# A change to a kernel

A Trainium2 kernel in Tile for eight cores. Each change is traced through the code before it is run; then its result is given, and at the end why.

## The inputs

From the reference program:

~~~python
kernel_name = 'mk_xattn_ffn_d1_seqx_r2_272f84'
~~~

The reference program's inputs, by name, type and shape, before any split over the cores:

~~~text
x: bfloat16 [2, 1024, 2048]
ctx_4096: bfloat16 [2, 2048, 2048]
L0_xattn_x1_scale: bfloat16 [1]
L0_xattn_x1_zp: bfloat16 [1]
L0_xattn_x2_scale: bfloat16 [1]
L0_xattn_x2_zp: bfloat16 [1]
L0_ffn_W_base: bfloat16 [2048, 2048]
L0_ffn_b_base: bfloat16 [2048]
L0_ffn_W_router: bfloat16 [8, 2048]
L0_ffn_lora_A: bfloat16 [8, 16, 2048]
L0_ffn_lora_B: bfloat16 [8, 2048, 16]
~~~

## The kernel

This version passes the check below.

~~~python
import concourse.bass as bass
import concourse.tile as tile
from concourse import mybir
from concourse.masks import make_identity
from concourse.libnrt import PhysicalAddress, get_dma_mask_from_physical, logical_to_physical_core_id
BF = mybir.dt.bfloat16
FP16 = mybir.dt.float16
F32 = mybir.dt.float32
U32 = mybir.dt.uint32
OP = mybir.AluOpType
AF = mybir.ActivationFunctionType
ET = mybir.EngineType
def input_shard_spec():
    return {
        "x": ("core_a", ("core_b", "hbm"), None),
        "ctx_4096": ("core_a", None, None),
        "L0_ffn_lora_A": (None, None, ("core_a", "core_b", "hbm")),
        "L0_ffn_W_router": (None, ("core_a", "core_b", "hbm")),
    }
def kernel(tc, ins, outs):
    nc = tc.nc
    x = ins["x"][:].flatten_outer_dims()
    ctx = ins["ctx_4096"][:].flatten_outer_dims()
    W = ins["L0_ffn_W_base"][:]
    bvec = ins["L0_ffn_b_base"][:]
    Wr = ins["L0_ffn_W_router"][:]
    lA = ins["L0_ffn_lora_A"][:].rearrange("e r d -> (e r) d")
    lB = ins["L0_ffn_lora_B"][:]
    out = outs[0][:].flatten_outer_dims()
    outv = out.rearrange("(r t p) d -> t p r d", r=8, t=2)
    NK = 16
    groups = [list(range(8))]
    def after(a, b):
        tc.add_manual_dep(
            a.ins,
            b.ins.name,
            mybir.DependencyInfo(mybir.DependencyClass.Sync, mybir.DependencyReason.DATA),
            reason="order",
        )
    with (
        tc.sbuf_pool(name="big", bufs=1) as big,
        tc.sbuf_pool(name="sm", bufs=1) as sm,
        tc.psum_pool(name="ps", bufs=8) as psp,
        tc.manual_schedule(engines={ET.PE, ET.DVE, ET.Activation, ET.Pool, ET.SP}),
    ):
        xs = [sm.tile([128, 2048], BF, name=f"xs{t}") for t in range(2)]
        qs = sm.tile([128, 4], BF, name="qs")
        qn = ("L0_xattn_x1_scale", "L0_xattn_x2_scale", "L0_xattn_x1_zp", "L0_xattn_x2_zp")
        for i in range(2):
            nc.scalar.dma_start(out=qs[:, i : i + 1], in_=ins[qn[i]][:].partition_broadcast(128))
        for h in range(2):
            nc.sync.dma_start(out=xs[0][:, 1024 * h : 1024 * h + 1024], in_=x[0:128, 1024 * h : 1024 * h + 1024])
        for i in range(2, 4):
            nc.gpsimd.dma_start(out=qs[:, i : i + 1], in_=ins[qn[i]][:].partition_broadcast(128))
        ctxs = [big.tile([128, 2, 2048], BF, name=f"ctx{p}") for p in range(8)]
        ctx_loads = []
        def load_ctx(k):
            ctx_loads.append(nc.sync.dma_start(out=ctxs[k // 2][:, k % 2, :], in_=ctx[128 * k : 128 * k + 128, :]))
        load_ctx(0)
        load_ctx(1)
        nc.sync.dma_start(out=xs[1][:], in_=x[128:256, :])
        pid = nc.sync.partition_id()
        Wn = big.tile([128, 2, 2048], BF, name="Wn")
        for j in range(4):
            nc.sync.dma_start(
                out=Wn[64 * (j % 2) : 64 * (j % 2) + 64, j // 2, :],
                in_=W[bass.ds(pid * 64 + 512 * j, 64), :],
            )
        lBn = sm.tile([128, 2, 8, 16], BF, name="lBn")
        for j in range(4):
            nc.sync.dma_start(
                out=lBn[64 * (j % 2) : 64 * (j % 2) + 64, j // 2],
                in_=lB[:, bass.ds(pid * 64 + 512 * j, 64), :].rearrange("e o r -> o e r"),
            )
        lAn = sm.tile([128, 256], BF, name="lAn")
        nc.sync.dma_start(out=lAn[:], in_=lA)
        Wrn = sm.tile([8, 256], BF, name="Wrn")
        nc.sync.dma_start(out=Wrn[:], in_=Wr)
        for k in range(2, NK):
            load_ctx(k)
        bias = sm.tile([128, 2048], BF, name="bias")
        nc.sync.dma_start(out=bias[:], in_=bvec.partition_broadcast(128))
        identb = sm.tile([128, 128], BF, name="identb")
        ident16 = sm.tile([128, 128], FP16, name="ident16")
        iota8 = sm.tile([128, 8], F32, name="iota8")
        mhalf = sm.tile([128, 1], F32, name="mhalf")
        warm = sm.tile([128, 1], F32, name="warm")
        nc.gpsimd.memset(mhalf[:], -0.5)
        nc.scalar.activation(warm[:], mhalf[:], AF.Identity, bias=mhalf[:], scale=1.0)
        make_identity(nc, ident16[:])
        nc.gpsimd.tensor_copy(identb[:], ident16[:])
        for e in range(8):
            nc.gpsimd.memset(iota8[:, e : e + 1], float(e))
        sc = sm.tile([128, 4], F32, name="sc")
        inv = sm.tile([128, 2], F32, name="inv")
        zo = sm.tile([128, 2], F32, name="zo")
        nzo = sm.tile([128, 2], F32, name="nzo")
        s12 = sm.tile([128, 1], F32, name="s12")
        nsz = sm.tile([128, 1], F32, name="nsz")
        ssq = sm.tile([128, 1], F32, name="ssq")
        def scalars_a():
            nc.vector.tensor_copy(sc[:], qs[:])
            nc.vector.tensor_scalar(zo[:], qs[:, 2:4], 1024.0, None, OP.add)
            nc.vector.reciprocal(inv[:], sc[:, 0:2])
            nc.vector.tensor_tensor(ssq[:], sc[:, 0:1], sc[:, 0:1], OP.mult)
        def scalars_b():
            nc.vector.tensor_scalar(nzo[:], zo[:], -1.0, None, OP.mult)
            nc.vector.tensor_tensor(s12[:], sc[:, 0:1], sc[:, 1:2], OP.mult)
            nc.vector.tensor_tensor(nsz[:], s12[:], nzo[:, 1:2], OP.mult)
        xqT = [sm.tile([128, NK, 128], FP16, name=f"xqT{t}") for t in range(2)]
        x1 = [sm.tile([128, 2048], F32, name=f"x1_{t}") for t in range(2)]
        xq = [sm.tile([128, 2048], FP16, name=f"xq{t}") for t in range(2)]
        st = [sm.tile([128, 4, 6], F32, name=f"st{t}") for t in range(4)]
        mv = [sm.tile([128, 2], F32, name=f"mv{t}") for t in range(4)]
        ve = [sm.tile([128, 1], F32, name=f"ve{t}") for t in range(4)]
        rs = [sm.tile([128, 1], F32, name=f"rs{t}") for t in range(4)]
        nm = [sm.tile([128, 1], F32, name=f"nm{t}") for t in range(4)]
        B = [sm.tile([128, 1], F32, name=f"B{t}") for t in range(2)]
        def x_bn(t, c):
            nc.vector.bn_stats(st[t][:, c, :], xs[t][:, 512 * c : 512 * c + 512])
        def rstd(i):
            nc.vector.bn_aggr(mv[i][:], st[i][:])
            if i < 2:
                nc.vector.tensor_scalar(ve[i][:], mv[i][:, 1:2], 1e-5, ssq[:], OP.add, OP.mult)
            else:
                nc.vector.tensor_scalar(ve[i][:], mv[i][:, 1:2], 1e-5, None, OP.add)
            nc.gpsimd.tensor_tensor(rs[i][:], ve[i][:], mhalf[:], OP.pow)
        def x_b(t):
            nc.vector.scalar_tensor_tensor(B[t][:], mv[t][:, 0:1], rs[t][:], zo[:, 0:1], OP.mult, OP.subtract)
        def x_q1(t, h):
            sl = slice(1024 * h, 1024 * h + 1024)
            nc.vector.tensor_scalar(xq[t][:, sl], xs[t][:, sl], rs[t][:], B[t][:], OP.mult, OP.subtract)
        def x_q2(t, h):
            sl = slice(1024 * h, 1024 * h + 1024)
            nc.vector.tensor_scalar(xq[t][:, sl], xq[t][:, sl], 1024.0, 1279.0, OP.max, OP.min)
        def tr8(src, h):
            pt = psp.tile([128, 8, 128], FP16, name="ps", tag="ps")
            for kk in range(8):
                nc.tensor.transpose(pt[:, kk, :], src[:, 1024 * h + 128 * kk : 1024 * h + 128 * kk + 128], ident16[:])
            return pt
        def x_ev(t, h, pt, eng):
            dst = xqT[t][:, 8 * h : 8 * h + 8, :]
            if eng == "v":
                nc.vector.tensor_scalar(dst, pt[:], nzo[:, 0:1], None, OP.add)
            else:
                nc.scalar.activation(dst, pt[:], AF.Identity, bias=nzo[:, 0:1], scale=1.0)
        rsum = [sm.tile([128, 1], F32, name=f"rsum{t}") for t in range(2)]
        corr = [sm.tile([128, 1], F32, name=f"corr{t}") for t in range(2)]
        def xc_rowsum(t):
            nc.scalar.activation(
                x1[t][:].bitcast(FP16)[:, 0:2048], xq[t][:], AF.Identity, bias=nzo[:, 0:1], scale=1.0, accum_out=rsum[t][:]
            )
        def xc_add(t):
            nc.vector.tensor_tensor(corr[t][:], rsum[t][:], nsz[:], OP.mult)
            nc.vector.tensor_scalar(x1[t][:], xs[t][:], corr[t][:], None, OP.add)
        WTm = big.tile([128, 4, 17, 64], BF, name="WTm")
        ATm = sm.tile([128, 2, 136], BF, name="ATm")
        WTa = [big.tile([128, 8, 17 * 64], BF, name=f"WTa{j}") for j in range(4)]
        ATa = sm.tile([128, 8, 2 * 136], BF, name="ATa")
        def prep_w():
            for g in range(4):
                pt = psp.tile([128, 4, 4, 64], BF, name="ps", tag="ps")
                ptv = pt[:].rearrange("p k j i -> p k (j i)")
                for kk in range(4):
                    for ob in range(2):
                        k = 4 * g + kk
                        nc.tensor.transpose(
                            ptv[:, kk, 128 * ob : 128 * ob + 128], Wn[:, ob, 128 * k : 128 * k + 128], identb[:]
                        )
                nc.scalar.copy(WTm[:, :, 4 * g : 4 * g + 4, :].rearrange("p j k i -> p k j i"), pt[:])
            pt = psp.tile([128, 1024], BF, name="ps", tag="ps")
            for ob in range(2):
                nc.tensor.transpose(
                    pt[:, 128 * ob : 128 * ob + 128], lBn[:, ob].rearrange("p e r -> p (e r)"), identb[:]
                )
            for kk in range(2):
                nc.tensor.transpose(pt[:, 256 + 128 * kk : 384 + 128 * kk], lAn[:, 128 * kk : 128 * kk + 128], identb[:])
                nc.tensor.transpose(
                    pt[:, 512 + 8 * kk : 520 + 8 * kk], Wrn[:, 128 * kk : 128 * kk + 128], identb[0:8, 0:8]
                )
            nc.scalar.copy(WTm[:, :, 16, :], pt[:, 0:256].rearrange("p (j i) -> p j i", j=4))
            nc.scalar.copy(ATm[:, :, 0:128], pt[:, 256:512].rearrange("p (k e) -> p k e", k=2))
            nc.scalar.copy(ATm[:, :, 128:136], pt[:, 512:528].rearrange("p (k e) -> p k e", k=2))
        def cq(k):
            src = ctxs[k // 2][:, k % 2, :]
            return src, src.bitcast(FP16)
        def cq1(k, eng):
            src, q = cq(k)
            if eng == "a":
                nc.scalar.activation(q, src, AF.Identity, bias=zo[:, 1:2], scale=inv[:, 1:2])
            elif eng == "p":
                nc.gpsimd.tensor_scalar(q, src, inv[:, 1:2], zo[:, 1:2], OP.mult, OP.add)
            else:
                nc.vector.tensor_scalar(q, src, inv[:, 1:2], zo[:, 1:2], OP.mult, OP.add)
        def cq2(k):
            _, q = cq(k)
            nc.vector.tensor_scalar(q, q, 1024.0, 1279.0, OP.max, OP.min)
        pat = [[], []]
        def mm(t, k, c):
            nc.tensor.matmul(
                pat[t][c][:],
                xqT[t][:, k, :],
                cq(k)[1][:, 512 * c : 512 * c + 512],
                start=(k == 0),
                stop=(k == NK - 1),
            )
        def attn(t, k):
            for c in range(4):
                if k == 0:
                    pat[t].append(psp.tile([128, 512], F32, name="ps", tag="ps"))
                mm(t, k, c)
        pw = psp.tile([128, 512], F32, name="ps", tag="ps")
        for i in range(10):
            nc.tensor.matmul(pw[:], xs[0][:, 1024:1152], xs[0][:, 1024:1536], start=True, stop=True)
        x_bn(0, 0)
        x_bn(0, 1)
        scalars_a()
        x_bn(0, 2)
        x_bn(0, 3)
        cq1(0, "a")
        rstd(0)
        scalars_b()
        cq1(1, "p")
        x_b(0)
        x_q1(0, 0)
        x_q1(0, 1)
        x_q2(0, 0)
        x_q2(0, 1)
        p00 = tr8(xq[0], 0)
        p01 = tr8(xq[0], 1)
        cq2(0)
        x_ev(0, 0, p00, "v")
        x_ev(0, 1, p01, "a")
        cq2(1)
        attn(0, 0)
        attn(0, 1)
        for c in range(4):
            x_bn(1, c)
        prep_w()
        rstd(1)
        cq1(2, "v")
        x_b(1)
        x_q1(1, 0)
        x_q1(1, 1)
        x_q2(1, 0)
        x_q2(1, 1)
        p10 = tr8(xq[1], 0)
        p11 = tr8(xq[1], 1)
        cq2(2)
        x_ev(1, 0, p10, "v")
        x_ev(1, 1, p11, "a")
        attn(1, 0)
        attn(1, 1)
        k1 = 2
        for k in range(2, 13):
            if k > 2:
                cq1(k, "a" if k in (5, 7, 10) else "v")
                cq2(k)
            if k == 7:
                xc_rowsum(0)
            if k == 9:
                xc_rowsum(1)
            if k == 10:
                xc_add(0)
            if k == 12:
                xc_add(1)
            attn(0, k)
            while k1 < 0.8 * (k + 1) - 0.4:
                attn(1, k1)
                k1 += 1
        with tc.collective(replica_groups=groups, shared_outs=[ATa[:], *[w[:] for w in WTa]], sems=5) as cc:
            for i, (dst, src) in enumerate(
                [(ATa[:], ATm[:].rearrange("p a b -> p (a b)"))]
                + [(WTa[j][:], WTm[:, j].rearrange("p k i -> p (k i)")) for j in range(4)]
            ):
                inc = cc.remote_dma_broadcast_einops(dst, src, remote_sem=cc.sems[i], repeat="R p f -> S p R f")
                if i == 0:
                    after(cc.last_trigger, ctx_loads[13])
                cc.wait_inc(cc.sems[i], inc, acquire=[dst])
        xfT = [sm.tile([128, NK, 128], FP16, name=f"xfT{t}", tag=f"xqT{t}") for t in range(2)]
        xf = [sm.tile([128, 2048], FP16, name=f"xf{t}", tag=f"xs{t}") for t in range(2)]
        hwT = [sm.tile([128, 128], BF, name=f"hwT{t}") for t in range(2)]
        def ln2_ev(t, c):
            sl = slice(512 * c, 512 * c + 512)
            nc.vector.scalar_tensor_tensor(x1[t][:, sl], pat[t][c][:], s12[:], x1[t][:, sl], OP.mult, OP.add)
            nc.vector.bn_stats(st[2 + t][:, c, :], x1[t][:, sl])
        def ln2_xf(t):
            rstd(2 + t)
            nc.vector.scalar_tensor_tensor(nm[2 + t][:], mv[2 + t][:, 0:1], -1.0, rs[2 + t][:], OP.mult, OP.mult)
            nc.vector.tensor_scalar(xf[t][:, 0:1024], x1[t][:, 0:1024], rs[2 + t][:], nm[2 + t][:], OP.mult, OP.add)
            nc.scalar.activation(
                xf[t][:, 1024:2048], x1[t][:, 1024:2048], AF.Identity, bias=nm[2 + t][:], scale=rs[2 + t][:]
            )
        def ln2_tr(t, h):
            pt = tr8(xf[t], h)
            if h == 0:
                nc.vector.tensor_copy(xfT[t][:, 0:8, :], pt[:])
            else:
                nc.scalar.copy(xfT[t][:, 8:16, :], pt[:])
        def addbias(t):
            nc.gpsimd.tensor_tensor(x1[t][:], x1[t][:], bias[:], OP.add)
        ph = [None, None]
        def lora_h(t):
            ph[t] = psp.tile([128, 136], F32, name="ps", tag="ps")
            for k in range(NK):
                nc.tensor.matmul(
                    ph[t][:],
                    xfT[t][:, k, :],
                    ATa[:, k // 2, 136 * (k % 2) : 136 * (k % 2) + 136],
                    start=(k == 0),
                    stop=(k == NK - 1),
                )
        def small(n, t, shape, dt=F32):
            return sm.tile(shape, dt, name=f"{n}_{t}")
        hw = [sm.tile([128, 8, 16], BF, name=f"hw{t}") for t in range(2)]
        def router(t):
            lg = small("lg", t, [128, 8])
            nc.vector.tensor_copy(lg[:], ph[t][:, 128:136])
            mx = small("mx", t, [128, 8])
            nc.vector.max(mx[:], lg[:])
            ix = small("ix", t, [128, 8], U32)
            d = small("d", t, [128, 1])
            nc.vector.tensor_tensor(d[:], mx[:, 1:2], mx[:, 0:1], OP.subtract)
            e = small("e", t, [128, 1])
            nc.scalar.activation(e[:], d[:], AF.Exp)
            nc.vector.max_index(ix[:], mx[:], lg[:])
            ixf = small("ixf", t, [128, 2])
            nc.vector.tensor_copy(ixf[:], ix[:, 0:2])
            den = small("den", t, [128, 1])
            nc.vector.tensor_scalar(den[:], e[:], 1.0, 0.5, OP.add, OP.mult)
            p0 = small("p0", t, [128, 1])
            nc.vector.reciprocal(p0[:], den[:])
            p1 = small("p1", t, [128, 1])
            nc.vector.tensor_tensor(p1[:], p0[:], e[:], OP.mult)
            w0 = small("w0", t, [128, 8])
            nc.vector.tensor_scalar(w0[:], iota8[:], ixf[:, 0:1], p0[:], OP.is_equal, OP.mult)
            w1 = small("w1", t, [128, 8])
            nc.vector.tensor_scalar(w1[:], iota8[:], ixf[:, 1:2], p1[:], OP.is_equal, OP.mult)
            w = small("ws", t, [128, 8])
            nc.vector.tensor_tensor(w[:], w0[:], w1[:], OP.add)
            nc.vector.tensor_tensor(
                hw[t][:],
                ph[t][:, 0:128].rearrange("p (e r) -> p e r", e=8),
                w[:].unsqueeze(2).to_broadcast([128, 8, 16]),
                OP.mult,
            )
        def hw_t(t):
            pt = psp.tile([128, 128], BF, name="ps", tag="ps")
            nc.tensor.transpose(pt[:], hw[t][:].rearrange("p e r -> p (e r)"), identb[:])
            nc.scalar.copy(hwT[t][:], pt[:])
        osb = [sm.tile([128, 2048], BF, name=f"osb{t}", tag=f"xq{t}") for t in range(2)]
        po = {}
        def ffn(p, ks):
            t, o, w = p
            if p not in po:
                po[p] = psp.tile([128, w], F32, name="ps", tag="ps")
            j, r = o // 512, (o % 512) // 64
            for k in ks:
                nc.tensor.matmul(
                    po[p][:],
                    hwT[t][:] if k == 16 else xfT[t][:, k, :],
                    WTa[j][:, r : r + w // 64, 64 * k : 64 * k + 64],
                    start=(k == 0),
                    stop=(k == 16),
                )
        def ffn_ev(p):
            t, o, w = p
            nc.vector.tensor_tensor(osb[t][:, o : o + w], po[p][:], x1[t][:, o : o + w], OP.add)
        order = [(0, 0, 512), (0, 512, 512), (1, 0, 512), (1, 512, 512), (0, 1024, 512), (1, 1024, 512), (0, 1536, 512)]
        order += [(1, 1536, 256), (1, 1792, 256)]
        flat = [c[:].rearrange("p a b -> p (a b)") for c in ctxs]
        recv = [f.rearrange("p (r f) -> p r f", r=8) for f in flat[:7]]
        recv += [flat[7][:, 2048 * h : 2048 * h + 2048].rearrange("p (r f) -> p r f", r=8) for h in range(2)]
        def send(cc, i):
            t, o, w = order[i]
            mine = osb[t][:, o : o + w]
            total = 3 * 16 + 4 * 8
            for arm in tc.SwitchCoreId([ET.Pool, ET.SP], n=256):
                rank = arm.logical % 8
                if rank:
                    dst = logical_to_physical_core_id(arm.logical - rank, arm.node_id_4)
                    mask = get_dma_mask_from_physical(arm.pa.phys, dst)
                    pd = PhysicalAddress.from_phys(dst, node_id=arm.node_id_4)
                    cc.remote_dma(
                        recv[i][:, rank, :],
                        mine,
                        remote_sem=cc.sems[i],
                        pid=pd.pnc,
                        routing_id=pd.rid,
                        dma_engine_mask=mask,
                    )
                else:
                    if i == 0:
                        cc.wait_entry_barrier(synchronizes=[recv[0]])
                    cc.wait_inc(cc.sems[i], total, acquire=[recv[i]])
                    nc.sync.dma_start(out=outv[t][:, 0, o : o + w], in_=mine)
                    nc.sync.dma_start(out=outv[t][:, 1:8, o : o + w], in_=recv[i][:, 1:8, :])
        for k in range(13, 16):
            cq1(k, "v")
            cq2(k)
        for c in range(4):
            for k in range(13, 16):
                mm(0, k, c)
            ln2_ev(0, c)
        ln2_xf(0)
        while k1 < 13:
            attn(1, k1)
            k1 += 1
        for c in range(4):
            for k in range(13, 16):
                mm(1, k, c)
            if c == 1:
                ln2_tr(0, 0)
            if c == 2:
                ln2_tr(0, 1)
        lora_h(0)
        ffn(order[0], range(16))
        ffn(order[1], range(16))
        for c in range(4):
            ln2_ev(1, c)
        addbias(0)
        router(0)
        ln2_xf(1)
        hw_t(0)
        ffn(order[0], [16])
        ffn(order[1], [16])
        ffn_ev(order[0])
        ffn_ev(order[1])
        ln2_tr(1, 0)
        ln2_tr(1, 1)
        addbias(1)
        lora_h(1)
        router(1)
        with tc.collective(replica_groups=groups, shared_outs=recv, sems=9) as cc:
            send(cc, 0)
            send(cc, 1)
            ffn(order[2], range(14))
            hw_t(1)
            ffn(order[2], range(14, 17))
            ffn_ev(order[2])
            send(cc, 2)
            for i in range(3, 9):
                ffn(order[i], range(17))
                ffn_ev(order[i])
                send(cc, i)
~~~

## The check

Each version is built for the chip and then run in the instruction-level simulator with its race detector on. The run must end, and the outputs must be finite and agree with the reference within bounds. A version can fail by a data race, a semaphore race, a deadlock, NaN or inf, wrong values, a read of memory that it has not written, or a refusal by the build. The simulator fills memory that was never written with NaN and refuses most reads of bytes that still belong to an earlier tile. Tile gives a tile its slot at its first write; tiles of one tag take their slots in the order in which the code first writes them, while other ready work may be reordered; a deadlock over slots is found when the kernel is built.

## Change 1, to the kernel above

~~~diff
--- before.py
+++ after.py
@@ -56,27 +56,31 @@
         ctx_loads = []
         def load_ctx(k):
             ctx_loads.append(nc.sync.dma_start(out=ctxs[k // 2][:, k % 2, :], in_=ctx[128 * k : 128 * k + 128, :]))
-        load_ctx(0)
-        load_ctx(1)
-        nc.sync.dma_start(out=xs[1][:], in_=x[128:256, :])
         pid = nc.sync.partition_id()
         Wn = big.tile([128, 2, 2048], BF, name="Wn")
-        for j in range(4):
-            nc.sync.dma_start(
-                out=Wn[64 * (j % 2) : 64 * (j % 2) + 64, j // 2, :],
-                in_=W[bass.ds(pid * 64 + 512 * j, 64), :],
-            )
+        def load_w(ob):
+            for i in range(2):
+                nc.sync.dma_start(
+                    out=Wn[64 * i : 64 * i + 64, ob, :], in_=W[bass.ds(pid * 64 + 512 * (2 * ob + i), 64), :]
+                )
         lBn = sm.tile([128, 2, 8, 16], BF, name="lBn")
+        lAn = sm.tile([128, 256], BF, name="lAn")
+        Wrn = sm.tile([8, 256], BF, name="Wrn")
+        load_w(0)
+        load_ctx(0)
+        nc.sync.dma_start(out=xs[1][:], in_=x[128:256, :])
+        load_ctx(1)
+        load_w(1)
+        load_ctx(2)
+        load_ctx(3)
         for j in range(4):
             nc.sync.dma_start(
                 out=lBn[64 * (j % 2) : 64 * (j % 2) + 64, j // 2],
                 in_=lB[:, bass.ds(pid * 64 + 512 * j, 64), :].rearrange("e o r -> o e r"),
             )
-        lAn = sm.tile([128, 256], BF, name="lAn")
         nc.sync.dma_start(out=lAn[:], in_=lA)
-        Wrn = sm.tile([8, 256], BF, name="Wrn")
         nc.sync.dma_start(out=Wrn[:], in_=Wr)
-        for k in range(2, NK):
+        for k in range(4, NK):
             load_ctx(k)
         bias = sm.tile([128, 2048], BF, name="bias")
         nc.sync.dma_start(out=bias[:], in_=bvec.partition_broadcast(128))
@@ -127,23 +131,19 @@
             nc.gpsimd.tensor_tensor(rs[i][:], ve[i][:], mhalf[:], OP.pow)
         def x_b(t):
             nc.vector.scalar_tensor_tensor(B[t][:], mv[t][:, 0:1], rs[t][:], zo[:, 0:1], OP.mult, OP.subtract)
-        def x_q1(t, h):
-            sl = slice(1024 * h, 1024 * h + 1024)
+        def x_q(t, k0, n):
+            sl = slice(128 * k0, 128 * (k0 + n))
             nc.vector.tensor_scalar(xq[t][:, sl], xs[t][:, sl], rs[t][:], B[t][:], OP.mult, OP.subtract)
-        def x_q2(t, h):
-            sl = slice(1024 * h, 1024 * h + 1024)
             nc.vector.tensor_scalar(xq[t][:, sl], xq[t][:, sl], 1024.0, 1279.0, OP.max, OP.min)
-        def tr8(src, h):
-            pt = psp.tile([128, 8, 128], FP16, name="ps", tag="ps")
-            for kk in range(8):
-                nc.tensor.transpose(pt[:, kk, :], src[:, 1024 * h + 128 * kk : 1024 * h + 128 * kk + 128], ident16[:])
+        def tr(src, k0, n):
+            pt = psp.tile([128, n, 128], FP16, name="ps", tag="ps")
+            for k in range(n):
+                nc.tensor.transpose(pt[:, k, :], src[:, 128 * (k0 + k) : 128 * (k0 + k) + 128], ident16[:])
             return pt
-        def x_ev(t, h, pt, eng):
-            dst = xqT[t][:, 8 * h : 8 * h + 8, :]
-            if eng == "v":
-                nc.vector.tensor_scalar(dst, pt[:], nzo[:, 0:1], None, OP.add)
-            else:
-                nc.scalar.activation(dst, pt[:], AF.Identity, bias=nzo[:, 0:1], scale=1.0)
+        def x_ev(t, k0, n, pt):
+            nc.scalar.activation(xqT[t][:, k0 : k0 + n, :], pt[:], AF.Identity, bias=nzo[:, 0:1], scale=1.0)
+        def x_tr(t, k0, n):
+            x_ev(t, k0, n, tr(xq[t], k0, n))
         rsum = [sm.tile([128, 1], F32, name=f"rsum{t}") for t in range(2)]
         corr = [sm.tile([128, 1], F32, name=f"corr{t}") for t in range(2)]
         def xc_rowsum(t):
@@ -157,17 +157,22 @@
         ATm = sm.tile([128, 2, 136], BF, name="ATm")
         WTa = [big.tile([128, 8, 17 * 64], BF, name=f"WTa{j}") for j in range(4)]
         ATa = sm.tile([128, 8, 2 * 136], BF, name="ATa")
-        def prep_w():
-            for g in range(4):
-                pt = psp.tile([128, 4, 4, 64], BF, name="ps", tag="ps")
-                ptv = pt[:].rearrange("p k j i -> p k (j i)")
-                for kk in range(4):
-                    for ob in range(2):
-                        k = 4 * g + kk
-                        nc.tensor.transpose(
-                            ptv[:, kk, 128 * ob : 128 * ob + 128], Wn[:, ob, 128 * k : 128 * k + 128], identb[:]
-                        )
-                nc.scalar.copy(WTm[:, :, 4 * g : 4 * g + 4, :].rearrange("p j k i -> p k j i"), pt[:])
+        def w_tr(ob):
+            pts = []
+            for g in range(2):
+                pt = psp.tile([128, 8, 2, 64], BF, name="ps", tag="ps")
+                for kk in range(8):
+                    k = 8 * g + kk
+                    nc.tensor.transpose(
+                        pt[:, kk].rearrange("p j i -> p (j i)"), Wn[:, ob, 128 * k : 128 * k + 128], identb[:]
+                    )
+                pts.append(pt)
+            return pts
+        def w_ev(ob, g, pt):
+            nc.scalar.copy(
+                WTm[:, 2 * ob : 2 * ob + 2, 8 * g : 8 * g + 8, :].rearrange("p j k i -> p k j i"), pt[:]
+            )
+        def prep_lora():
             pt = psp.tile([128, 1024], BF, name="ps", tag="ps")
             for ob in range(2):
                 nc.tensor.transpose(
@@ -186,15 +191,17 @@
             return src, src.bitcast(FP16)
         def cq1(k, eng):
             src, q = cq(k)
-            if eng == "a":
-                nc.scalar.activation(q, src, AF.Identity, bias=zo[:, 1:2], scale=inv[:, 1:2])
-            elif eng == "p":
-                nc.gpsimd.tensor_scalar(q, src, inv[:, 1:2], zo[:, 1:2], OP.mult, OP.add)
-            else:
-                nc.vector.tensor_scalar(q, src, inv[:, 1:2], zo[:, 1:2], OP.mult, OP.add)
-        def cq2(k):
+            for e, sl in eng:
+                if e == "a":
+                    nc.scalar.activation(q[:, sl], src[:, sl], AF.Identity, bias=zo[:, 1:2], scale=inv[:, 1:2])
+                elif e == "p":
+                    nc.gpsimd.tensor_scalar(q[:, sl], src[:, sl], inv[:, 1:2], zo[:, 1:2], OP.mult, OP.add)
+                else:
+                    nc.vector.tensor_scalar(q[:, sl], src[:, sl], inv[:, 1:2], zo[:, 1:2], OP.mult, OP.add)
+        lo, hi, al = slice(0, 1024), slice(1024, 2048), slice(0, 2048)
+        def cq2(k, sl=al):
             _, q = cq(k)
-            nc.vector.tensor_scalar(q, q, 1024.0, 1279.0, OP.max, OP.min)
+            nc.vector.tensor_scalar(q[:, sl], q[:, sl], 1024.0, 1279.0, OP.max, OP.min)
         pat = [[], []]
         def mm(t, k, c):
             nc.tensor.matmul(
@@ -205,69 +212,87 @@
                 stop=(k == NK - 1),
             )
         def attn(t, k):
-            for c in range(4):
+            for c in range(4 - t):
                 if k == 0:
                     pat[t].append(psp.tile([128, 512], F32, name="ps", tag="ps"))
                 mm(t, k, c)
         pw = psp.tile([128, 512], F32, name="ps", tag="ps")
-        for i in range(10):
-            nc.tensor.matmul(pw[:], xs[0][:, 1024:1152], xs[0][:, 1024:1536], start=True, stop=True)
+        def warm_pe(n):
+            for i in range(n):
+                nc.tensor.matmul(pw[:], xs[0][:, 1024:1152], xs[0][:, 1024:1536], start=True, stop=True)
+        warm_pe(3)
         x_bn(0, 0)
         x_bn(0, 1)
         scalars_a()
         x_bn(0, 2)
         x_bn(0, 3)
-        cq1(0, "a")
+        w0 = w_tr(0)
         rstd(0)
         scalars_b()
-        cq1(1, "p")
+        cq1(0, [("a", lo), ("p", hi)])
+        warm_pe(2)
         x_b(0)
-        x_q1(0, 0)
-        x_q1(0, 1)
-        x_q2(0, 0)
-        x_q2(0, 1)
-        p00 = tr8(xq[0], 0)
-        p01 = tr8(xq[0], 1)
-        cq2(0)
-        x_ev(0, 0, p00, "v")
-        x_ev(0, 1, p01, "a")
-        cq2(1)
+        x_q(0, 0, 4)
+        x_tr(0, 0, 4)
+        cq2(0, lo)
+        cq2(0, hi)
+        w_ev(0, 0, w0[0])
         attn(0, 0)
-        attn(0, 1)
+        w1 = w_tr(1)
         for c in range(4):
             x_bn(1, c)
-        prep_w()
+        cq1(1, [("a", lo), ("p", hi)])
         rstd(1)
-        cq1(2, "v")
+        cq2(1, lo)
+        cq2(1, hi)
+        w_ev(0, 1, w0[1])
+        attn(0, 1)
         x_b(1)
-        x_q1(1, 0)
-        x_q1(1, 1)
-        x_q2(1, 0)
-        x_q2(1, 1)
-        p10 = tr8(xq[1], 0)
-        p11 = tr8(xq[1], 1)
-        cq2(2)
-        x_ev(1, 0, p10, "v")
-        x_ev(1, 1, p11, "a")
+        x_q(1, 0, 4)
+        x_tr(1, 0, 4)
+        cq1(2, [("p", al)])
+        w_ev(1, 0, w1[0])
+        w_ev(1, 1, w1[1])
         attn(1, 0)
         attn(1, 1)
-        k1 = 2
-        for k in range(2, 13):
-            if k > 2:
-                cq1(k, "a" if k in (5, 7, 10) else "v")
-                cq2(k)
-            if k == 7:
-                xc_rowsum(0)
-            if k == 9:
-                xc_rowsum(1)
-            if k == 10:
-                xc_add(0)
-            if k == 12:
-                xc_add(1)
-            attn(0, k)
-            while k1 < 0.8 * (k + 1) - 0.4:
-                attn(1, k1)
-                k1 += 1
+        x_q(0, 4, 4)
+        cq2(2)
+        attn(0, 2)
+        attn(1, 2)
+        x_tr(0, 4, 4)
+        cq1(3, [("v", al)])
+        cq2(3)
+        attn(0, 3)
+        x_q(1, 4, 4)
+        k1 = 3
+        for g in range(4, 13, 3):
+            cq1(g, [("p", al)])
+            cq1(g + 1, [("a", al)])
+            cq2(g)
+            cq1(g + 2, [("v", al)])
+            cq2(g + 1)
+            cq2(g + 2)
+            for k in range(g, g + 3):
+                attn(0, k)
+                while k1 < 0.75 * k + 0.5:
+                    attn(1, k1)
+                    k1 += 1
+                if k == 4:
+                    x_tr(1, 4, 4)
+                    prep_lora()
+                if k == 5:
+                    x_q(0, 8, 8)
+                    x_tr(0, 8, 8)
+                if k == 6:
+                    x_q(1, 8, 8)
+                    xc_rowsum(0)
+                if k == 8:
+                    x_tr(1, 8, 8)
+                if k == 9:
+                    xc_rowsum(1)
+                    xc_add(0)
+                if k == 12:
+                    xc_add(1)
         with tc.collective(replica_groups=groups, shared_outs=[ATa[:], *[w[:] for w in WTa]], sems=5) as cc:
             for i, (dst, src) in enumerate(
                 [(ATa[:], ATm[:].rearrange("p a b -> p (a b)"))]
@@ -292,7 +317,7 @@
                 xf[t][:, 1024:2048], x1[t][:, 1024:2048], AF.Identity, bias=nm[2 + t][:], scale=rs[2 + t][:]
             )
         def ln2_tr(t, h):
-            pt = tr8(xf[t], h)
+            pt = tr(xf[t], 8 * h, 8)
             if h == 0:
                 nc.vector.tensor_copy(xfT[t][:, 0:8, :], pt[:])
             else:
@@ -300,9 +325,10 @@
         def addbias(t):
             nc.gpsimd.tensor_tensor(x1[t][:], x1[t][:], bias[:], OP.add)
         ph = [None, None]
-        def lora_h(t):
-            ph[t] = psp.tile([128, 136], F32, name="ps", tag="ps")
-            for k in range(NK):
+        def lora_h(t, ks):
+            if 0 in ks:
+                ph[t] = psp.tile([128, 136], F32, name="ps", tag="ps")
+            for k in ks:
                 nc.tensor.matmul(
                     ph[t][:],
                     xfT[t][:, k, :],
@@ -366,11 +392,14 @@
         def ffn_ev(p):
             t, o, w = p
             nc.vector.tensor_tensor(osb[t][:, o : o + w], po[p][:], x1[t][:, o : o + w], OP.add)
-        order = [(0, 0, 512), (0, 512, 512), (1, 0, 512), (1, 512, 512), (0, 1024, 512), (1, 1024, 512), (0, 1536, 512)]
-        order += [(1, 1536, 256), (1, 1792, 256)]
+        order = [(0, 0, 512), (0, 512, 512), (0, 1024, 512), (1, 0, 512), (1, 512, 512), (1, 1024, 512), (0, 1536, 512)]
+        order += [(1, 1536, 256), (1, 1792, 128), (1, 1920, 128)]
         flat = [c[:].rearrange("p a b -> p (a b)") for c in ctxs]
-        recv = [f.rearrange("p (r f) -> p r f", r=8) for f in flat[:7]]
-        recv += [flat[7][:, 2048 * h : 2048 * h + 2048].rearrange("p (r f) -> p r f", r=8) for h in range(2)]
+        recv = []
+        room = 0
+        for t, o, w in order:
+            recv.append(flat[room // 4096][:, room % 4096 : room % 4096 + 8 * w].rearrange("p (r f) -> p r f", r=8))
+            room += 8 * w
         def send(cc, i):
             t, o, w = order[i]
             mine = osb[t][:, o : o + w]
@@ -395,9 +424,15 @@
                     cc.wait_inc(cc.sems[i], total, acquire=[recv[i]])
                     nc.sync.dma_start(out=outv[t][:, 0, o : o + w], in_=mine)
                     nc.sync.dma_start(out=outv[t][:, 1:8, o : o + w], in_=recv[i][:, 1:8, :])
-        for k in range(13, 16):
-            cq1(k, "v")
-            cq2(k)
+        cq1(13, [("p", al)])
+        cq1(14, [("a", al)])
+        cq2(13)
+        cq1(15, [("v", al)])
+        cq2(14)
+        cq2(15)
+        while k1 < 11:
+            attn(1, k1)
+            k1 += 1
         for c in range(4):
             for k in range(13, 16):
                 mm(0, k, c)
@@ -406,40 +441,46 @@
         while k1 < 13:
             attn(1, k1)
             k1 += 1
-        for c in range(4):
+        for c in range(3):
             for k in range(13, 16):
                 mm(1, k, c)
-            if c == 1:
+        pat[1].append(psp.tile([128, 512], F32, name="ps", tag="ps"))
+        for k in range(NK):
+            mm(1, k, 3)
+            if k == 7:
                 ln2_tr(0, 0)
-            if c == 2:
+            if k == 11:
                 ln2_tr(0, 1)
-        lora_h(0)
+        lora_h(0, range(16))
         ffn(order[0], range(16))
-        ffn(order[1], range(16))
         for c in range(4):
             ln2_ev(1, c)
         addbias(0)
         router(0)
         ln2_xf(1)
+        ffn(order[1], range(10))
         hw_t(0)
+        ffn(order[1], range(10, 16))
         ffn(order[0], [16])
         ffn(order[1], [16])
+        ln2_tr(1, 0)
         ffn_ev(order[0])
+        ln2_tr(1, 1)
         ffn_ev(order[1])
-        ln2_tr(1, 0)
-        ln2_tr(1, 1)
         addbias(1)
-        lora_h(1)
+        ffn(order[2], range(17))
+        lora_h(1, range(16))
         router(1)
-        with tc.collective(replica_groups=groups, shared_outs=recv, sems=9) as cc:
-            send(cc, 0)
-            send(cc, 1)
-            ffn(order[2], range(14))
+        ffn_ev(order[2])
+        with tc.collective(replica_groups=groups, shared_outs=recv, sems=len(order)) as cc:
+            for i in range(3):
+                send(cc, i)
+            ffn(order[3], range(14))
             hw_t(1)
-            ffn(order[2], range(14, 17))
-            ffn_ev(order[2])
-            send(cc, 2)
-            for i in range(3, 9):
+            ffn(order[3], range(14, 17))
+            ffn_ev(order[3])
+            send(cc, 3)
+            for i in range(4, len(order)):
                 ffn(order[i], range(17))
                 ffn_ev(order[i])
                 send(cc, i)
~~~

### Trace

1. The diff, in order.
 - Loads: the SP queue order changes. `load_w(ob)` fills `Wn`, `lBn/lAn/Wrn` are created earlier, and ctx 0..3 are interleaved with them.
 - `x_q1/x_q2/tr8/x_ev` become `x_q/tr/x_ev/x_tr` over k0,n blocks of `xq`, `xqT` and tag `ps`.
 - `prep_w` splits into `w_tr` (two full-bank tiles per ob), `w_ev` and `prep_lora`.
 - `cq1/cq2` take slices, with more work on Pool.
 - `attn(1,·)` covers 3 columns, and column 3 of t=1 runs late in its own tile.
 - The main loop runs in groups of three.
 - `lora_h` takes `ks`. `order` has 10 entries, `recv` is computed from `room`, and sems=10.
 - The tail is reordered: order[2] moves before the collective, and three sends are issued at once.

2. Loads. `Wn[64*i.., ob]` receives rows `pid*64 + 512*(2*ob+i)`. The old j=2·ob+i gave the same partition half (j%2) and slot (j//2), so all four quarters are covered. `pid` is assigned before the first use. The `load_ctx` calls run 0,1,2,3,4..15, so `ctx_loads[13]` is still k=13 for `after(cc.last_trigger, ctx_loads[13])`. No load waits on compute.

3. x blocks. Does every `xq` block exist before its transpose?
 - t=0: `x_q(0,0,4)`, `x_q(0,4,4)` and `x_q(0,8,8)` cover 0..15. Each precedes its `x_tr`.
 - t=1: `x_q(1,0,4)`, `x_q(1,4,4)`, then `x_q(1,8,8)` at k=6. The transposes come after `x_q(1,0,4)`, at k=4 and at k=8.
 - `xc_rowsum(0)` at k=6 follows `x_q(0,8,8)` at k=5. `xc_rowsum(1)` at k=9 follows k=6.
 - `xc_add(0)` at 9 and `xc_add(1)` at 12 follow their row sums and overwrite all the scratch in `x1`. `nzo` comes from `scalars_b`, before the first `x_ev`.

4. Does any matmul read `xqT` too early? The loop is run by hand, with k1=3 at entry.
 - k=4: limit 3.5, attn(1,3). Then `x_tr(1,4,4)`.
 - k=5: 4.25, attn(1,4), filled one step before. Then `x_tr(0,8,8)`.
 - k=6: 5.0, none.
 - k=7: 5.75, attn(1,5).
 - k=8: 6.5, attn(1,6); attn(0,8) uses the block from k=5. Then `x_tr(1,8,8)`.
 - k=9: 7.25, attn(1,7).
 - k=10: 8.0, none, since 8<8 is false.
 - k=11: 8.75, attn(1,8), filled at k=8.
 - k=12: 9.5, attn(1,9), k1=10.

 `while k1 < 11` adds 10, and `while k1 < 13` adds 11 and 12. The tails add 13..15 for columns 0..2. `for k in range(NK): mm(1, k, 3)` covers column 3 from start to stop. Nothing is skipped or doubled.

5. Quantisation of ctx. The slices `lo` and `hi` together cover 2048 for k=0 and 1, in both `cq1` and `cq2`. k=2 is Pool, 3 is DVE, groups 4..12 are p,a,v, and 13..15 are p,a,v. Each k has one `cq1` and one `cq2` before its `mm`. The cast is in place between two 2-byte types at equal offsets. All Pool operands are SBUF, so the Pool ban on PSUM is not touched. Pool and ACT write disjoint column halves of the same tile, and the `cq2` reads follow both under tracked dependencies.

6. Weight transposes. A tile `[128, 8, 2, 64]` BF holds 1024·2 = 2048 bytes, one bank. Transposing `Wn[:, ob, 128k..]` gives columns (j i), with j the half within ob. `w_ev` puts these in `WTm[:, 2ob:2ob+2, 8g:8g+8]`, and the source order p,k,j,i matches. Four calls cover j 0..3 and k 0..15, and `prep_lora` fills k=16 and `ATm`. The first collective therefore sends complete data. The Trainium skill's PSUM page says 2-byte transposes write aligned word pairs correctly with unit step and even runs. Every run here is 128, or 8 for the router.

7. PSUM slots, eight of one tag. Can an instruction wait for a slot freed only behind itself?
 - pw, w0a, w0b, the x tile and pat[0]×4 make 8, which fits exactly.
 - w1a and w1b need two of: pw (last use `warm_pe(2)`), the x tile (`x_ev` first on ACT), w0a (`w_ev(0,0)`). All are issued earlier.
 - `x_tr(1,0,4)` takes the third of these, or w0b after `w_ev(0,1)`. ACT work before that is only `cq1(1)` lo, which needs a DMA and DVE scalars.
 - pat[1]×3 needs three of four non-pat[0] slots. The evictions `w_ev(0,1)`, `x_ev(1)`, `w_ev(1,0)` and `w_ev(1,1)` precede and depend only on earlier PE work.
 - The steady state is 4+3 = 7, leaving one slot for `x_tr` and `prep_lora`. At k=4 the lora tile waits for `x_ev(1,4,4)`. ACT before it holds `cq1(5)`, which needs no PE result. At k=5, `x_tr(0,8,8)` needs `x_q(0,8,8)`, behind `cq2(5)` on DVE, behind that same ACT instruction. No cycle appears.
 - Would strict rotation break this? pat[1][1] would then land on a live pat[0] slot. The slots come from a free pool, and eight long-lived pat tiles among short ones already worked that way in the earlier version.

8. Late PSUM. pat[1][3] is first written after `ln2_ev(0,c)` frees pat[0]'s banks. Live then are pat[1]×4, two ln2 transpose tiles, ph0 and po0, at most 8. The next tile is po1, written after `ln2_ev(1,·)` in code. DVE reaches those through `ln2_tr(0,0)`'s copy, whose transposes sit at k==7 of the column-3 loop, before the final mm's. `ln2_tr(0,0)` needs only `ln2_xf(0)`, which is independent of t=1. Afterwards po0, po1, the hw tile, two transposes, po2 and ph1 are at most 7. The interleaved transposes clear bits only in their own bank, so column 3's accumulation survives.

9. Tag reuse. `xfT[0]` first writes after the last mm(0,15,3). `xfT[1]` writes in `ln2_tr(1,0)`, after mm(1,15,3). `osb` takes `xq` slots after `xc_rowsum`. `xf` takes `xs` after `xc_add`. Column 3 still reads `ctx` late: are those bytes overwritten by peers? `recv` is first written in the second collective, where `shared_outs=recv` covers all eight ctx tiles. Those matmuls are earlier accesses to the same tiles and are ordered before entry.

10. Tail order. `router(0)` follows `lora_h(0)`. `hw_t(0)` sits between range(10) and range(10,16) of order[1], and [16] comes after it. order[2]=(0,1024,512) uses t=0 only, and `addbias(0)` precedes `ffn_ev`. order[3]=(1,0,512) runs range(14), `hw_t(1)`, then 14..16, with `addbias(1)` earlier. DVE places `ln2_tr(1,0)`'s copy before `ffn_ev(order[0])`; its transposes need xf[1], produced earlier on DVE and ACT. The local names `w0`, `w1` in `router` do not clash with the outer ones.

11. Receive areas. Seven entries of 512 fill flat[0..6]. The rest take flat[7] at 0..2048, 2048..3072 and 3072..4096, ending exactly at the tile end. The output ranges for t=1 are 0,512,1024,1536(256),1792(128),1920(128), which is complete. WTa rows are 4:6 and 6:8 for the last two. `total` = 80 comes from engine masks per sender: widths 512 and 256 shared it before, so width 128 should too. Each piece has its own semaphore, `sems=len(order)`=10. Three early sends stall rank 0's SP on peers' sends, which depend on nothing from rank 0 beyond entry and the weights that it broadcasts in the first collective.

12. Weighing. The riskiest new access is the late `mm(1, k, 3)` reading ctx bytes that become `recv`. It is closed by `shared_outs=recv` opening after those matmuls. The tightest resource is the single spare bank during the loop, and its evictions are all issued ahead. Small doubt remains over the builder's slot choice and the 256-byte remote rows. The forecast is that the version passes.

Verdict before the run: it passes the check (chance of passing: 88 in 100).

### Result

The version passed the check.

## Why change 1 passed

A near version deadlocked:

~~~text
concourse.bass_interp.DeadlockException: Deadlock detected!
Tile ps_352 (needed by I-353, InstMatmult from kernel.py::141) is waiting for a slot of tag 'ps' (without tag= or offset=, a tile's tag is its name) of pool 'ps' (bufs=8); all of that tag's slots are held by ps_275, ps_277, ps_279, ps_281, ps_329, ps_331, ps_333, ps_335.
If the tiles on a line above must be live at the same time, raise bufs= for their tag or give some of them another tag.
Core 0, ins I-354, InstMatmult from kernel.py::141 deadlocked waiting for instruction I-353, InstMatmult from kernel.py::141 to start in instruction I-354
[cut]
~~~

From that version to this one:

~~~diff
--- before.py
+++ after.py
@@ -213,5 +213,5 @@
             )
         def attn(t, k):
-            for c in range(4):
+            for c in range(4 - t):
                 if k == 0:
                     pat[t].append(psp.tile([128, 512], F32, name="ps", tag="ps"))
@@ -275,5 +275,5 @@
             for k in range(g, g + 3):
                 attn(0, k)
-                while k1 < 0.5 * k + 1.5:
+                while k1 < 0.75 * k + 0.5:
                     attn(1, k1)
                     k1 += 1
@@ -431,5 +431,5 @@
         cq2(14)
         cq2(15)
-        while k1 < 9:
+        while k1 < 11:
             attn(1, k1)
             k1 += 1
@@ -442,10 +442,13 @@
             attn(1, k1)
             k1 += 1
-        for c in range(4):
+        for c in range(3):
             for k in range(13, 16):
                 mm(1, k, c)
-            if c == 1:
+        pat[1].append(psp.tile([128, 512], F32, name="ps", tag="ps"))
+        for k in range(NK):
+            mm(1, k, 3)
+            if k == 7:
                 ln2_tr(0, 0)
-            if c == 2:
+            if k == 11:
                 ln2_tr(0, 1)
         lora_h(0, range(16))
~~~

The easiest place to break is the PSUM tag `ps` with `bufs=8`. `x_tr(0, 4, 4)` now comes after `attn(1, 0)`, and `x_tr(1, 4, 4)`, `prep_lora()` and both `8, 8` transposes come later still, while the accumulators stay live until their k=15 products are evicted. `for c in range(4 - t)` opens three tiles for t=1, so 4+3=7 are held and one slot turns over for the short tiles.

The near version had `range(4)`, so 4+4=8. Its message lists exactly eight holders, four from ps_275 to ps_281 and four from ps_329 to ps_335. The numbers step by two within each four, as one tile and one matmul per column in `attn(t, 0)` give. Counting tiles and instructions in code order from ps_275 as the first tile of `pat[0]` puts the first tile of `pat[1]` at 329 and the tile of `x_tr(0, 4, 4)` at 352, the one that waits. That transpose feeds `xqT[0]` for k=4 to 7, which `pat[0]` needs in order to finish. `pat[1]` needs `x_tr(1, 4, 4)`, which stands behind it in TensorE's order, so no holder could be released.

The rule that a new tile waits for a slot when all of its tag are held is in the message; the live ranges come from the code. The fourth column is kept correct by its own `pat[1].append(...)` after `ln2_ev(0, c)` and by `mm(1, k, 3)` over all of `range(NK)`, with start at k=0 and stop at k=15.

On a chip. No chip run of this version is shown, and a pass in the simulator leaves that open.

The trace in hindsight. The forecast was right. Step 7 decided it with "4+3 = 7, leaving one slot", and step 8 placed the late tile. One support in step 7 goes less far than its words may suggest: "eight long-lived pat tiles among short ones already worked that way in the earlier version". There every `tr8` on `xq` and `prep_w()` precedes `attn(1, 0)`, and the next `ps` tile follows `ln2_ev(0, c)`; no short tile is needed while all eight are held. Step 7 also skips `x_tr(0, 4, 4)`, the first user of the spare slot. Step 11's "engine masks per sender" is a guess about unprinted helper code. The pass settles, for the simulator, the doubts of step 12 about slot choice and 256-byte rows.

To carry over. When short PSUM tiles are moved in among long accumulation groups of the same tag, count the accumulators live at each short tile's first write, and check that at least one slot remains whose release does not depend on that tile.
